# A change to a kernel

A Trainium2 kernel in Tile for eight cores. Each change is traced through the code before it is run; then its result is given, and at the end why.

## The inputs

From the reference program:

~~~python
kernel_name = 'mk_adaln_d1_jaxref_r8_807a4a'
~~~

The reference program's inputs, by name, type and shape, before any split over the cores:

~~~text
L0_attn_x: bfloat16 [16, 256, 128]
L0_attn_W_Q: bfloat16 [128, 128]
L0_attn_W_K: bfloat16 [128, 128]
L0_attn_W_V: bfloat16 [128, 128]
L0_attn_W_O: bfloat16 [128, 128]
L0_ffn_ln_w: bfloat16 [128]
L0_ffn_Wg: bfloat16 [128, 8]
L0_ffn_bg: bfloat16 [8]
L0_ffn_W1a: bfloat16 [8, 128, 512]
L0_ffn_b1a: bfloat16 [8, 512]
L0_ffn_W1b: bfloat16 [8, 128, 512]
L0_ffn_b1b: bfloat16 [8, 512]
L0_ffn_W2: bfloat16 [8, 512, 128]
L0_ffn_b2: bfloat16 [8, 128]
L0_c: bfloat16 [16, 128]
L0_wmod: bfloat16 [128, 768]
~~~

## The kernel

This version passes the check below.

~~~python
from contextlib import ExitStack
import numpy as np
import ml_dtypes
import concourse.bass as bass
import concourse.tile as tile
from concourse import mybir
F32, BF, F16 = mybir.dt.float32, mybir.dt.bfloat16, mybir.dt.float16
A = mybir.AluOpType
AX = mybir.AxisListType
AF = mybir.ActivationFunctionType
def input_shard_spec():
    eight = ("core_a", "core_b", "hbm")
    return {"L0_attn_x": (eight, None, None), "L0_c": (eight, None)}
def _tables():
    theta = 1.0 / 10000.0 ** (np.arange(0, 8, 2, dtype=np.float32) / 8)
    ang = np.outer(np.arange(256, dtype=np.float32), theta)
    ang = np.concatenate([ang, ang], -1)
    cos, sin = np.cos(ang).T, np.sin(ang).T
    tq = np.concatenate([cos, sin, cos, sin], 0)
    tk = np.concatenate([cos, cos, sin, sin], 0)
    return np.stack([np.tile(tq, (4, 1)), np.tile(tk, (4, 1))], 1).astype(np.float16)
def _selections():
    ident = np.eye(128, dtype=np.float32)
    flip = np.zeros((8, 8), np.float32)
    for i in range(4):
        flip[i + 4, i] = -1.0
        flip[i, i + 4] = 1.0
    plain = np.eye(8, dtype=np.float32)
    sel = np.zeros((2, 128, 512), np.float32)
    for h in range(16):
        g, j = divmod(h, 4)
        c0 = g * 128 + j * 32
        for side, parts in enumerate(((plain, flip, plain, flip), (plain, plain, flip, flip))):
            for k, part in enumerate(parts):
                sel[side, 8 * h : 8 * h + 8, c0 + 8 * k : c0 + 8 * k + 8] = part
    return np.concatenate([ident, sel[0], sel[1]], 1).astype(ml_dtypes.bfloat16)
def _masks():
    big = -1e30
    k = np.arange(32)[:, None, None]
    j = np.arange(4)[None, :, None]
    n = np.arange(128)[None, None, :]
    a1 = np.where(32 * j + k > n, big, 0.0)
    rep = np.tile(np.eye(32)[:, None, :], (1, 4, 1))
    oh = np.zeros((32, 4, 128))
    for g in range(4):
        oh[g, g, :] = -1.0
    one = np.concatenate([m.reshape(32, -1) for m in (a1[:, 0:1], rep, oh, a1[:, 1:])], 1)
    a2 = np.where(n > 32 * j + k, big, 0.0).reshape(32, -1)
    tiled = np.tile(one, (4, 1))
    return np.concatenate([tiled[:, 0:768], np.tile(a2, (4, 1)), tiled[:, 768:]], 1).astype(ml_dtypes.bfloat16)
def kernel(tc: tile.TileContext, ins: dict, outs: list) -> None:
    nc = tc.nc
    x_in, out = ins["L0_attn_x"], outs[0]
    V, S, G, T = nc.vector, nc.scalar, nc.gpsimd, nc.tensor
    SCALE = float(1.0 / np.sqrt(8.0))
    SPLIT = 4
    tab_d = nc.inline_tensor(_tables(), name="rope_tables")
    sel_d = nc.inline_tensor(_selections(), name="selections")
    msk_d = nc.inline_tensor(_masks(), name="masks")
    with tc.sbuf_pool(name="const", bufs=1) as C, tc.sbuf_pool(name="work", bufs=2) as W, tc.psum_pool(
        name="ps", bufs=2
    ) as PS, ExitStack() as order:
        EN = mybir.EngineType
        order.enter_context(tc.manual_schedule(engines={EN.PE, EN.DVE, EN.Activation}))
        early = ExitStack()
        PR = early.enter_context(tc.psum_pool(name="pr", bufs=3))
        def ring(name="r"):
            return PR.tile([128, 2, 512], F32, tag="r", bufs=3, name=name)
        experts = {}
        def bank(name, dt=F32):
            return experts["pool"].tile([128, 512 if dt == F32 else 1024], dt, tag="c", bufs=6, name=name)
        def extra(dt=F32, name="m"):
            return bank(name, dt) if experts else small(dt, name)
        def small(dt=F32, name="m"):
            return PS.tile([128, 512 if dt == F32 else 1024], dt, tag="m", bufs=2, name=name)
        x = C.tile([128, 2, 2, 128], BF, name="x")
        nc.sync.dma_start(out=x[:], in_=x_in.rearrange("b (p i) d -> p b i d", i=2))
        cT = C.tile([128, 2], BF, name="cT")
        S.dma_start(out=cT[:], in_=ins["L0_c"].rearrange("b d -> d b"))
        S.preload_act_table_set("exp_and_others")
        sel = C.tile([128, 1152], BF, name="sel")
        wqkvo = C.tile([128, 4, 128], BF, name="wqkvo")
        wmod = C.tile([128, 768], BF, name="wmod")
        tab = C.tile([128, 2, 256], F16, name="tab")
        msk = C.tile([128, 1664], BF, name="msk")
        nc.sync.dma_start(out=wmod[:, 0:256], in_=ins["L0_wmod"][:, 0:256])
        nc.sync.dma_start(out=sel[:], in_=sel_d[:, :])
        nc.sync.dma_start(out=wqkvo[:, 0, :], in_=ins["L0_attn_W_Q"][:, :])
        nc.sync.dma_start(out=wqkvo[:, 1, :], in_=ins["L0_attn_W_K"][:, :])
        nc.sync.dma_start(out=tab[:], in_=tab_d[:, :, :])
        nc.sync.dma_start(out=wqkvo[:, 2, :], in_=ins["L0_attn_W_V"][:, :])
        nc.sync.dma_start(out=wqkvo[:, 3, :], in_=ins["L0_attn_W_O"][:, :])
        nc.sync.dma_start(out=msk[:, 0:1408], in_=msk_d[:, 0:1408])
        nc.sync.dma_start(out=wmod[:, 256:768], in_=ins["L0_wmod"][:, 256:768])
        rep = msk[:, 128:256].rearrange("p (g n) -> p g n", g=4)
        oh = msk[:, 256:768].rearrange("p (g n) -> p g n", g=4)
        a2 = msk[:, 768:1280].rearrange("p (j n) -> p j n", j=4)
        a1 = [msk[:, 0:128]] + [msk[:, 1280 + 128 * k : 1408 + 128 * k] for k in range(3)]
        lnw = C.tile([128, 1], BF, name="lnw")
        nc.sync.dma_start(out=lnw[:], in_=ins["L0_ffn_ln_w"].rearrange("(d one) -> d one", one=1))
        wg = C.tile([128, 8], BF, name="wg")
        nc.sync.dma_start(out=wg[:], in_=ins["L0_ffn_Wg"][:, :])
        bg = C.tile([128, 8], BF, name="bg")
        nc.sync.dma_start(out=bg[:], in_=ins["L0_ffn_bg"][:].partition_broadcast(128))
        w1a = [C.tile([128, 512], BF, name=f"w1a{e}") for e in range(8)]
        w1b = [C.tile([128, 512], BF, name=f"w1b{e}") for e in range(8)]
        w2 = [C.tile([128, 4, 128], BF, name=f"w2{e}") for e in range(8)]
        b1a = C.tile([128, 8, 4], BF, name="b1a")
        b1b = C.tile([128, 8, 4], BF, name="b1b")
        b2 = C.tile([8, 128], BF, name="b2")
        nc.sync.dma_start(out=b1a[:], in_=ins["L0_ffn_b1a"].rearrange("e (p c) -> p e c", c=4))
        nc.sync.dma_start(out=b1b[:], in_=ins["L0_ffn_b1b"].rearrange("e (p c) -> p e c", c=4))
        nc.sync.dma_start(out=b2[:], in_=ins["L0_ffn_b2"][:, :])
        for e in range(8):
            nc.sync.dma_start(out=w1a[e][:], in_=ins["L0_ffn_W1a"][e])
            nc.sync.dma_start(out=w1b[e][:], in_=ins["L0_ffn_W1b"][e])
            nc.sync.dma_start(out=w2[e][:], in_=ins["L0_ffn_W2"][e].rearrange("(p c) d -> p c d", c=4))
        nc.sync.dma_start(out=msk[:, 1408:1664], in_=msk_d[:, 1408:1664])
        wz = C.tile([128, 512], BF, name="wz")
        V.memset(wz[:], 0.0)
        pwz = small(name="pwz")
        def warm(p, n):
            for _ in range(n):
                T.matmul(p[:, 0:512], wz[:, 0:128], wz[:], start=True, stop=True, skip_group_check=True)
        warm(pwz, 8)
        ident = sel[:, 0:128]
        id16 = C.tile([128, 128], F16, name="id16")
        zero = C.tile([128, 1], F32, name="zero")
        one16 = C.tile([128, 1], F16, name="one16")
        V.memset(one16[:], 1.0)
        va = [C.tile([128, 2, 16, 9], F16, name=f"va{b}") for b in range(2)]
        mz = [[C.tile([128, 256], BF, name=f"mz{b}{h}") for h in range(2)] for b in range(2)]
        for b in range(2):
            for h in range(2):
                G.memset(mz[b][h][:], 0.0)
            G.memset(va[b][:], 1.0)
        st = C.tile([128, 2, 2, 6], F32, name="st")
        mv = C.tile([128, 2, 2, 2], F32, name="mv")
        z = [C.tile([128, 2, 128], F16, name=f"z{b}") for b in range(2)]
        mhalf = C.tile([128, 2], F32, name="mhalf")
        biast = C.tile([128, 1], F32, name="biast")
        BIAS = float(72.0 / SCALE)
        V.memset(biast[:], BIAS)
        V.memset(mhalf[:], -0.5)
        def rsqrt(dst, src, eps):
            V.tensor_scalar_add(dst, src, float(eps))
            G.tensor_tensor(dst, dst, mhalf[:], A.pow)
        def ln1(b):
            rs = C.tile([128, 2], F32, name=f"rs{b}")
            for i in range(2):
                V.bn_stats(st[:, b, i, :], x[:, b, i, :])
            yield
            for i in range(2):
                V.bn_aggr(mv[:, b, i, :], st[:, b, i, :])
            yield
            rsqrt(rs[:], mv[:, b, :, 1], 1e-5)
            yield
            for i in range(2):
                V.tensor_scalar(z[b][:, i, :], x[:, b, i, :], mv[:, b, i, 0:1], rs[:, i : i + 1], A.subtract, A.mult)
                yield
        n0, n1 = ln1(0), ln1(1)
        cs = C.tile([128, 2], F32, name="cs")
        sc = C.tile([128, 2], F16, name="sc")
        scb = C.tile([128, 2, 128], F16, name="scb")
        mT = C.tile([128, 4], F32, name="modT")
        S.activation(cs[:], cT[:], AF.Exp, scale=-1.0)
        next(n0)
        next(n0)
        V.tensor_scalar_add(cs[:], cs[:], 1.0)
        next(n0)
        V.reciprocal(cs[:], cs[:])
        next(n1)
        V.tensor_mul(sc[:], cs[:], cT[:])
        G.tensor_copy(scb[:], sc[:].unsqueeze(2).to_broadcast([128, 2, 128]))
        next(n1)
        V.tensor_copy(id16[:], ident)
        next(n1)
        pm = small(name="pm")
        for k in range(2):
            T.matmul(pm[:, 2 * k : 2 * k + 2], wmod[:, k * 128 : (k + 1) * 128], sc[:], start=k == 0, stop=k == 1, skip_group_check=True)
        next(n0)
        next(n0)
        V.tensor_copy(mT[:, 0:2], pm[:, 0:2])
        V.tensor_scalar_add(mT[:, 2:4], pm[:, 2:4], 1.0)
        warm(pwz, 1)
        next(n1)
        wqk = C.tile([128, 2, 512], BF, name="wqk")
        wv = C.tile([128, 128], BF, name="wv")
        woT = C.tile([128, 128], F32, name="woT")
        def weights():
            p = ring("pw")
            for i in range(2):
                T.matmul(p[:, i, :], wqkvo[:, i, :], sel[:, 128 + 512 * i : 640 + 512 * i], start=True, stop=True)
            S.copy(wqk[:, 0, :], p[:, 0, :])
            S.copy(wqk[:, 1, :], p[:, 1, :])
            pvo = small(name="pvo")
            T.matmul(pvo[:, 0:128], wqkvo[:, 2, :], ident, start=True, stop=False, skip_group_check=True)
            T.matmul(pvo[:, 128:256], wqkvo[:, 3, :], ident, start=False, stop=True, skip_group_check=True)
            S.copy(wv[:], pvo[:, 0:128])
            S.copy(woT[:], pvo[:, 128:256])
        h1 = [C.tile([128, 256], F16, name=f"h1{b}") for b in range(2)]
        qt = [C.tile([128, 4, 256], F16, name=f"qt{b}") for b in range(2)]
        kt = [C.tile([128, 4, 256], F16, name=f"kt{b}") for b in range(2)]
        def h1_of(b):
            pz = small(F16, "pz")
            for i in range(2):
                T.transpose(pz[:, i * 128 : (i + 1) * 128], z[b][:, i, :], id16[:])
            dst = h1[b][:].rearrange("d (p i) -> d i p", i=2)
            src = pz[:, 0:256].rearrange("d (i p) -> d i p", i=2)
            if b == 0:
                V.tensor_scalar(dst, src, mT[:, 2 + b : 3 + b], mT[:, b : b + 1], A.mult, A.add)
            else:
                S.activation(dst, src, AF.Identity, bias=mT[:, b : b + 1], scale=mT[:, 2 + b : 3 + b])
        def proj(b, side):
            p = ring("pqk")
            for g in range(4):
                T.matmul(p[:, g // 2, (g % 2) * 256 : (g % 2) * 256 + 256], wqk[:, side, g * 128 : (g + 1) * 128], h1[b][:], start=g % 2 == 0, stop=g % 2 == 1, skip_group_check=True)
            return p[:].rearrange("p k (g s) -> p (k g) s", g=2)
        def tabb(side, lo, hi):
            return tab[:, side : side + 1, lo:hi].to_broadcast([128, 4, hi - lo])
        def rope(dst, src, side, lo, hi):
            V.tensor_tensor(dst[:, :, lo:hi], src[:, :, lo:hi], tabb(side, lo, hi), A.mult)
        def p1_mm(b, h):
            slot = ring("p1")
            warm(slot[:, 0, :], 3 * (b + h == 0))
            for i in range(2):
                at = [slot[:, jj, :].rearrange("p (g i t) -> p g i t", g=4, i=2)[:, :, i, :] for jj in range(2)]
                for g in range(4):
                    for jj in range(2):
                        r = slice(64 * h + 32 * jj, 64 * h + 32 * jj + 32)
                        T.matmul(at[jj][:, g, :], qt[b][r, g, i * 128 : (i + 1) * 128], kt[b][r, g, 0:64], start=i + g == 0, stop=i == 1 and g == 3, skip_group_check=True)
                for c in range(2 - 2 * i):
                    for jj in range(2):
                        r = slice(64 * h + 32 * jj, 64 * h + 32 * jj + 32)
                        T.matmul(at[jj][:, :, 32 * c : 32 * c + 32], a1[c][r, :], rep[r, :, :], start=False, stop=False, skip_group_check=True)
            return slot
        def p1_max(b, h, slot):
            dst = mz[b][h][:].rearrange("p (j k) -> p j k", j=4)[:, 2 * h : 2 * h + 2, 0:8]
            V.tensor_reduce(dst, slot[:].rearrange("p b (k t) -> p b k t", k=8), AX.X, A.max)
        mrow = [[C.tile([128, 2, 128], BF, name=f"mrow{b}{h}") for h in range(2)] for b in range(2)]
        def m_rows(b, h, bias, src=None, act=False):
            pt = small(BF, "pt")
            for i in range(2):
                T.transpose(pt[:, i * 128 : (i + 1) * 128], mz[b][h if src is None else src][:].rearrange("p (c i) -> p i c", i=2)[:, i, :], ident)
            r = slice(64 * h, 64 * h + 64)
            src_ = pt[r, 0:256].rearrange("p (i s) -> p i s", i=2)
            if act:
                S.activation(mrow[b][h][r, :, :], src_, AF.Identity, bias=biast[r, :])
            else:
                V.tensor_scalar_add(mrow[b][h][r, :, :], src_, bias)
        def p1_true(b):
            for i in range(2):
                for tb in range(i + 1):
                    for j in range(4):
                        p = bank("p1")
                        r = slice(32 * j, 32 * j + 32)
                        for g in range(4):
                            T.matmul(p[:, g * 128 : (g + 1) * 128], qt[b][r, g, i * 128 : (i + 1) * 128], kt[b][r, g, tb * 128 : (tb + 1) * 128], start=g == 0, stop=g == 3 and tb != i, skip_group_check=True)
                        if tb == i:
                            for jt in range(4):
                                T.matmul(p[:].rearrange("p (g n) -> p g n", g=4)[:, :, 32 * jt : 32 * jt + 32], a1[jt][r, :], rep[r, :, :], start=False, stop=jt == 3, skip_group_check=True)
                        dst = mz[b][0][:].rearrange("p (j g i) -> p j g i", j=4, i=2)[:, j, 0:4, i]
                        ms = W.tile([128, 4], F32, name="ms")
                        V.tensor_reduce(ms[:], p[:].rearrange("p (g t) -> p g t", g=4), AX.X, A.max)
                        if tb == 0:
                            V.tensor_copy(dst, ms[:])
                        else:
                            V.tensor_tensor(dst, dst, ms[:], A.max)
        avs, o16 = {}, {}
        den = C.tile([128, 2, 2], F32, name="den")
        def half(b, i, tb, h, wide=True):
            if wide:
                slot = ring("p2")
                at = [slot[:, jj, :] for jj in range(2)]
            else:
                at = [bank("p2")[:] for _ in range(2)]
            for g in range(4):
                for jj in range(2):
                    r = slice(64 * h + 32 * jj, 64 * h + 32 * jj + 32)
                    T.matmul(at[jj][:, g * 128 : (g + 1) * 128], kt[b][r, g, tb * 128 : (tb + 1) * 128], qt[b][r, g, i * 128 : (i + 1) * 128], start=g == 0, stop=False, skip_group_check=True)
            for g in range(4):
                for jj in range(2):
                    r = slice(64 * h + 32 * jj, 64 * h + 32 * jj + 32)
                    T.matmul(at[jj][:, g * 128 : (g + 1) * 128], oh[r, g, :], mrow[b][h][r, i, :], start=False, stop=g == 3 and i != tb, skip_group_check=True)
            if i == tb:
                for c in range(4):
                    for jj in range(2):
                        r = slice(64 * h + 32 * jj, 64 * h + 32 * jj + 32)
                        T.matmul(at[jj].rearrange("p (g n) -> p g n", g=4)[:, :, 32 * c : 32 * c + 32], a2[r, c, :], rep[r, :, :], start=False, stop=c == 3, skip_group_check=True)
            pe = W.tile([128, 8, 128], BF, name="pe", bufs=6)
            if wide:
                S.activation(pe[:], slot[:].rearrange("p j (g s) -> p (j g) s", g=4), AF.Exp, scale=SCALE)
            else:
                for jj in range(2):
                    S.activation(pe[:, 4 * jj : 4 * jj + 4, :], at[jj].rearrange("p (g s) -> p g s", g=4), AF.Exp, scale=SCALE)
            return pe
        def av_half(b, i, tb, h, pe):
            if i + h == 0:
                avs[b] = small(name="av")
            av = avs[b][:, 144 * i : 144 * i + 144]
            for jj in range(2):
                for g in range(4):
                    hd = 4 * g + 2 * h + jj
                    T.matmul(av[:, 9 * hd : 9 * hd + 9], pe[:, 4 * jj + g, :], va[b][:, tb, hd, :], start=i + tb + h + jj + g == 0, stop=i + tb + h + jj + g == 7, skip_group_check=True)
        def evacuate(b):
            avv = avs[b][:, 0:288].rearrange("p (h k) -> p h k", k=9)
            rd = W.tile([128, 32], F32, name="rd")
            V.reciprocal(rd[:], avv[:, :, 8])
            o = W.tile([128, 32, 8], F16, name="o")
            V.tensor_tensor(o[:], avv[:, :, 0:8], rd[:].unsqueeze(2).to_broadcast([128, 32, 8]), A.mult)
            V.tensor_reduce(den[:, b, :], avv[:, :, 8].rearrange("p (i h) -> p i h", i=2), AX.X, A.max)
            o16[b] = o
        x1 = [C.tile([128, 2, 128], F32, name=f"x1{b}") for b in range(2)]
        xnT = C.tile([128, 2, 256], F16, name="xnT")
        wgt = [C.tile([128, 2, 8], F32, name=f"wgt{b}") for b in range(2)]
        w16 = [C.tile([128, 2, 8], F16, name=f"w16{b}") for b in range(2)]
        acc = [C.tile([128, 2, 128], F32, name=f"acc{b}") for b in range(2)]
        def out_t(b):
            po = small(F16, "po")
            for i in range(2):
                T.transpose(po[:, i * 128 : (i + 1) * 128], o16[b][:, 16 * i : 16 * i + 16, :].rearrange("p h k -> p (h k)"), id16[:])
            oT = W.tile([128, 256], F16, name="oT")
            yield oT
            (S.copy if b else V.tensor_copy)(oT[:], po[:, 0:256])
            yield oT
            return oT
        def out_proj(b, oT):
            ov_ = oT[:].rearrange("d (p i) -> d i p", i=2)
            px = small(name="px")
            for i in range(2):
                T.matmul(px[:, i * 128 : (i + 1) * 128], ov_[:, i, :], wo[:, b, :], start=i == 0, stop=False, skip_group_check=True)
                T.matmul(px[:, i * 128 : (i + 1) * 128], ident, x[:, b, i, :], start=False, stop=i == 1, skip_group_check=True)
            return px
        def ln2(b, px):
            pv = px[:, 0:256].rearrange("p (i d) -> p i d", i=2)
            st2 = W.tile([128, 2, 6], F32, name="st2")
            mv2 = W.tile([128, 2, 2], F32, name="mv2")
            r2 = W.tile([128, 2], F32, name="r2")
            y = W.tile([128, 2, 128], F32, name="y")
            h = W.tile([128, 2, 128], F16, name="h")
            ss = W.tile([128, 2], F32, name="ss")
            xn = W.tile([128, 2, 128], F16, name="xn")
            for i in range(2):
                V.bn_stats(st2[:, i, :], pv[:, i, :])
            for i in range(2):
                V.bn_aggr(mv2[:, i, :], st2[:, i, :])
            rsqrt(r2[:], mv2[:, :, 1], 1e-5)
            yield
            for i in range(2):
                V.scalar_tensor_tensor(y[:, i, :], pv[:, i, :], mv2[:, i, 0:1], cb1[:, b, :], A.subtract, A.mult)
            yield
            for i in range(2):
                V.scalar_tensor_tensor(h[:, i, :], y[:, i, :], r2[:, i : i + 1], sb[:, b, :], A.mult, A.add)
            yield
            for i in range(2):
                sq = W.tile([128, 128], F16, name="sq")
                V.scalar_tensor_tensor(sq[:], h[:, i, :], 1.0, h[:, i, :], A.mult, A.mult, accum_out=ss[:, i : i + 1])
            yield
            rsqrt(ss[:], ss[:], 128.0 * float(np.finfo(np.float32).eps))
            (S.copy if b else V.tensor_copy)(x1[b][:], pv)
            yield
            for i in range(2):
                V.tensor_scalar(xn[:, i, :], h[:, i, :], ss[:, i : i + 1], None, A.mult)
            yield
            pt = extra(F16, "pxn")
            for i in range(2):
                T.transpose(pt[:, i * 128 : (i + 1) * 128], xn[:, i, :], id16[:])
            yield
            if b:
                S.activation(xnT[:, b, :], pt[:, 0:256], AF.Copy, scale=lnw2[:])
            else:
                V.tensor_scalar(xnT[:, b, :], pt[:, 0:256], lnw2[:], None, A.mult)
            yield
        wT = C.tile([8, 2, 256], F16, name="wT")
        pls = {}
        def router(b):
            pl = extra(name="pl")
            pls[b] = pl
            for i in range(2):
                T.matmul(pl[:, 8 * i : 8 * i + 8], xnT[:, b, i * 128 : (i + 1) * 128], wg[:], start=i == 0, stop=False, skip_group_check=True)
            yield
            lg = W.tile([128, 2, 8], F32, name="lg")
            top = W.tile([128, 2, 8], F32, name="top")
            nv = W.tile([128, 2], F32, name="nv")
            ex = W.tile([128, 2, 8], F32, name="ex")
            V.tensor_tensor(lg[:], pl[:, 0:16].rearrange("p (i e) -> p i e", i=2), bg[:].unsqueeze(1).to_broadcast([128, 2, 8]), A.add)
            yield
            for i in range(2):
                V.max(top[:, i, :], lg[:, i, :])
            yield
            V.tensor_tensor(nv[:], top[:, :, 0], top[:, :, 1], A.add)
            yield
            V.scalar_tensor_tensor(ex[:], nv[:].unsqueeze(2).to_broadcast([128, 2, 8]), -0.5, lg[:], A.mult, A.add)
            yield
            S.activation(ex[:], ex[:], AF.Tanh, bias=zero[:])
            yield
            V.tensor_scalar(ex[:], ex[:], 0.5, 0.5, A.mult, A.add)
            yield
            for i in range(2):
                V.scalar_tensor_tensor(wgt[b][:, i, :], lg[:, i, :], top[:, i, 1:2], ex[:, i, :], A.is_ge, A.mult)
            yield
            V.tensor_copy(w16[b][:], wgt[b][:])
            yield
        def gates_t():
            pw = extra(F16, "pw")
            for b in range(2):
                for i in range(2):
                    T.transpose(pw[0:8, b * 256 + i * 128 : b * 256 + (i + 1) * 128], w16[b][:, i, :], id16[:])
            yield
            S.copy(wT[:], pw[0:8, 0:512].rearrange("e (b s) -> e b s", b=2))
            yield
        def add_bias(b):
            pb = extra(name="pb")
            for i in range(2):
                T.matmul(pb[:, i * 128 : (i + 1) * 128], wT[:, b, i * 128 : (i + 1) * 128], b2[:], start=i == 0, stop=i == 1, skip_group_check=True)
            yield
            bt = W.tile([128, 2, 128], F32, name="bt")
            S.copy(bt[:], pb[:, 0:256].rearrange("p (i d) -> p i d", i=2))
            G.tensor_tensor(acc[b][:], acc[b][:], bt[:], A.add)
            yield
        modb = C.tile([128, 2, 4, 128], F32, name="modb")
        qk1 = [C.tile([128, 4, 256], F16, name=f"qk1{k}") for k in range(2)]
        def piece(side, half_):
            p = small(name="pq")
            for k in range(2):
                g = 2 * half_ + k
                T.matmul(p[:, k * 256 : k * 256 + 256], wqk[:, side, g * 128 : (g + 1) * 128], h1[1][:], start=k == 0, stop=k == 1, skip_group_check=True)
            S.copy(qk1[side][:, 2 * half_ : 2 * half_ + 2, :], p[:].rearrange("p (g s) -> p g s", g=2))
        def modulation(b):
            pmb = small(name="pmb")
            T.matmul(pmb[:], scb[:, b, :], wmod[:, 256:768], start=True, stop=True)
            S.copy(modb[:, b, :, :], pmb[:].rearrange("p (k d) -> p k d", k=4))
        def vals(b):
            pv = small(name="pv")
            for i in range(2):
                T.matmul(pv[:, i * 128 : (i + 1) * 128], h1[b][:, i * 128 : (i + 1) * 128], wv[:], start=i == 0, stop=i == 1, skip_group_check=True)
            S.copy(va[b][:, :, :, 0:8], pv[:, 0:256].rearrange("p (q h i) -> p q h i", q=2, h=16))
        ga = C.tile([128, 2, 128], F32, name="ga")
        gb = C.tile([128, 2, 128], F32, name="gb")
        wo = C.tile([128, 2, 128], F16, name="wo")
        cb1 = C.tile([128, 2, 128], F16, name="cb1")
        sb = C.tile([128, 2, 128], F16, name="sb")
        lnw2 = C.tile([128, 1], F32, name="lnw2")
        G.tensor_scalar(lnw2[:], lnw[:], float(np.sqrt(128.0)), None, A.mult)
        def clamp(E, dst, raw, nm):
            pos = C.tile(list(dst.shape), F32, name=nm + "pos")
            hi = C.tile(list(dst.shape), F32, name=nm + "hi")
            lo = C.tile(list(dst.shape), F32, name=nm + "lo")
            E.tensor_scalar(pos[:], raw, 0.0, 0.5, A.is_ge, A.mult)
            E.tensor_scalar(hi[:], raw, 0.25, -0.25, A.max, A.add)
            E.tensor_scalar(lo[:], raw, -0.25, 0.25, A.min, A.add)
            E.tensor_scalar(pos[:], pos[:], 1.0, -0.25, A.mult, A.add)
            E.tensor_tensor(hi[:], hi[:], lo[:], A.add)
            E.tensor_tensor(dst, hi[:], pos[:], A.add)
        def gates_attn(b):
            clamp(V, ga[:, b, :], modb[:, b, 0, :], f"ga{b}")
            G.tensor_tensor(wo[:, b, :], woT[:], ga[:, b, :], A.mult)
            G.tensor_scalar(cb1[:, b, :], modb[:, b, 2, :], 1.0, None, A.add)
            G.tensor_copy(sb[:, b, :], modb[:, b, 1, :])
            clamp(G, gb[:, b, :], modb[:, b, 3, :], f"gb{b}")
        def go(n):
            pe[n] = half(*seq[n])
        def av(n):
            av_half(*seq[n], pe[n])
            b = seq[n][0]
            for _ in range(HEAT):
                T.matmul(avs[b][:, 288:512], wz[:, 0:128], wz[:, 0:224], start=False, stop=False, skip_group_check=True)
        pe = {}
        seq = [(b, i, tb, h) for b in range(2) for h in range(2) for i, tb in ((0, 0), (1, 0), (1, 1))]
        HEAT = 2
        h1_of(0)
        weights()
        next(n1)
        pq = proj(0, 0)
        h1_of(1)
        pk = proj(0, 1)
        rope(qt[0], pq, 0, 0, 128)
        rope(kt[0], pk, 1, 0, 64)
        rope(qt[0], pq, 0, 128, 256)
        piece(0, 0)
        s0 = p1_mm(0, 0)
        rope(kt[0], pk, 1, 64, 128)
        p1_max(0, 0, s0)
        s0 = p1_mm(0, 1)
        piece(0, 1)
        piece(1, 0)
        piece(1, 1)
        vals(0)
        m_rows(0, 0, BIAS, act=True)
        p1_max(0, 1, s0)
        go(0)
        rope(kt[0], pk, 1, 128, 256)
        go(1)
        m_rows(0, 1, BIAS)
        V.tensor_tensor(qt[1][:], qk1[0][:], tabb(0, 0, 256), A.mult)
        V.tensor_tensor(kt[1][:], qk1[1][:], tabb(1, 0, 256), A.mult)
        go(2)
        av(0)
        modulation(0)
        go(3)
        av(1)
        s1 = p1_mm(1, 0)
        p1_max(1, 0, s1)
        go(4)
        av(2)
        vals(1)
        gates_attn(0)
        m_rows(1, 0, BIAS)
        go(5)
        av(3)
        s1 = p1_mm(1, 1)
        p1_max(1, 1, s1)
        go(6)
        av(4)
        m_rows(1, 1, BIAS)
        go(7)
        av(5)
        evacuate(0)
        modulation(1)
        go(8)
        t0 = out_t(0)
        next(t0)
        oT0 = next(t0)
        av(6)
        l0 = ln2(0, out_proj(0, oT0))
        next(l0)
        go(9)
        av(7)
        next(l0)
        next(l0)
        next(l0)
        go(10)
        av(8)
        next(l0)
        gates_attn(1)
        go(11)
        av(9)
        next(l0)
        av(10)
        hot = ring("hot")
        def heat(n):
            for _ in range(n):
                T.matmul(hot[:, 0, :], wz[:, 0:128], wz[:], start=True, stop=True, skip_group_check=True)
        next(l0)
        next(l0)
        heat(2)
        av(11)
        S.activation(zero[:], wz[:, 0:1], AF.Silu)
        evacuate(1)
        t1_ = out_t(1)
        heat(2)
        next(t1_)
        oT1 = next(t1_)
        wgb = [[C.tile([128, 2, 128], F32, name=f"wgb{b}{k}") for k in range(1 + 2 * b)] for b in range(2)]
        t1 = [C.tile([128, 2, 128], F32, name=f"t1{b}") for b in range(2)]
        mine = [C.tile([128, 2, 128], BF, name=f"mine{b}") for b in range(2)]
        early.close()
        experts["pool"] = order.enter_context(tc.psum_pool(name="pe", bufs=6))
        def ab_mm(e, c, lo, n):
            both_ = n == 256
            if both_:
                c_ = bank("ab")
                p = c_[:, 0:n], c_[:, n : 2 * n]
            else:
                p = bank("a")[:], bank("b")[:]
            xs = xnT[:].rearrange("p b s -> p (b s)")[:, lo : lo + n]
            if lo == 0 and n == 256:
                T.matmul(p[0], wz[:, 0:128], wz[:, 0:256], start=True, stop=True, skip_group_check=True)
            T.matmul(p[0], w1a[e][:].rearrange("p (f c) -> p c f", c=4)[:, c, :], xs, start=True, stop=not both_, skip_group_check=True)
            T.matmul(p[1], w1b[e][:].rearrange("p (f c) -> p c f", c=4)[:, c, :], xs, start=not both_, stop=True, skip_group_check=True)
            return p
        def ab_glu(p, e, c, n, keep=None, between=(), m=0):
            s_ = W.tile([128, 512], F16, name="s_", bufs=4)
            S.activation(s_[:, 0:n], p[0], AF.Silu, bias=b1a[:, e, c : c + 1])
            for f in between:
                f()
            u_ = W.tile([128, 512], F16, name="u_", bufs=8) if keep is None else keep[m % 2][c]
            V.scalar_tensor_tensor(u_[:, 0:n], p[1], b1b[:, e, c : c + 1], s_[:, 0:n], A.add, A.mult)
            return u_
        def gate_rows(b, e, k):
            G.tensor_tensor(wgb[b][k][:], gb[:, b : b + 1, :].to_broadcast([128, 2, 128]), wgt[b][:, :, e : e + 1].to_broadcast([128, 2, 128]), A.mult)
        def residual(b):
            G.tensor_tensor(t1[b][:], acc[b][:], gb[:, b : b + 1, :].to_broadcast([128, 2, 128]), A.mult)
            G.tensor_tensor(t1[b][:], t1[b][:], x1[b][:], A.add)
        def down(py, e, us, bs, cs_):
            nt = 2 * len(bs)
            for q in range(nt):
                for c in cs_:
                    T.matmul(py[:, q * 128 : (q + 1) * 128], us[c][:, q * 128 : (q + 1) * 128], w2[e][:, c, :], start=q + c == 0, stop=q == nt - 1 and c == 3, skip_group_check=True)
        ready = {}
        def close(b):
            V.tensor_tensor(mine[b][:], ready[b][:], t1[b][:], A.add)
        def gate(e, py, bs, k, act):
            b = bs[k]
            src = py[:, 256 * k : 256 * k + 256].rearrange("p (i d) -> p i d", i=2)
            first_ = e == 0 and b == 0 or e == SPLIT and b == 1
            yw = acc[b] if first_ else W.tile([128, 2, 128], F32, name="yw", bufs=7)
            kind = ends.get((e, b))
            if kind is not None:
                V.tensor_tensor(yw[:], src, wgb[b][kind][:], A.mult)
                if kind == 0:
                    ready[b] = yw
                    if b:
                        close(b)
                else:
                    (V if kind == 1 else G).tensor_tensor(t1[b][:], t1[b][:], yw[:], A.add)
                return
            if act:
                for i in range(2):
                    S.activation(yw[:, i, :], src[:, i, :], AF.Copy, scale=wgt[b][:, i, e : e + 1])
            else:
                V.tensor_tensor(yw[:], src, wgt[b][:, :, e : e + 1].to_broadcast([128, 2, 128]), A.mult)
            if not first_:
                G.tensor_tensor(acc[b][:], acc[b][:], yw[:], A.add)
        carry = [[C.tile([128, 256], F16, name=f"carry{m}{c}") for c in range(4)] for m in range(2)]
        steps = [(e, 0, 256, (0,)) for e in range(SPLIT)] + [(e, 0, 512, (0, 1)) for e in range(SPLIT, 8)] + [(e, 256, 256, (1,)) for e in range(SPLIT)]
        us = {}
        def slots(lo, hi, hooks, begun=()):
            begun = list(begun)
            pys = {}
            for k in range(lo, hi):
                m, c = divmod(k, 4)
                e, at, n, bs = steps[m]
                p = begun.pop(0) if begun else ab_mm(e, c, at, n)
                us[k] = ab_glu(p, e, c, n, carry if m >= SPLIT - 2 and m < SPLIT else None, hooks.get((k, 0), ()), m)
                if k >= 4:
                    finish_step((k - 4) // 4, (k % 4,), pys)
                for f in hooks.get((k, 1), ()):
                    f()
                for d in (k - 7, k - 9):
                    if d >= 0 and d % 4 == 0 and (d == k - 9) == (len(steps[d // 4][3]) == 2):
                        gates_of(d // 4, pys, True)
            if hi == 4 * len(steps):
                for q in (0, 2):
                    finish_step(len(steps) - 1, (q, q + 1), pys)
                gates_of(len(steps) - 1, pys, True)
        def finish_step(m, cs_, pys):
            e, at, n, bs = steps[m]
            if cs_[0] == 0:
                pys[m] = small(name="py")
            for _ in range({0: 3, 1: 2}.get(m, 0)):
                if cs_[0]:
                    T.matmul(pys[m][:, 256:512], wz[:, 0:128], wz[:, 0:256], start=False, stop=False, skip_group_check=True)
            down(pys[m], e, {c: us[4 * m + c] for c in cs_}, bs, cs_)
            if cs_[-1] == 3:
                gates_of(m, pys, False)
        def on_act(m, k):
            return len(steps[m][3]) == 2 and k == 1 or len(steps[m][3]) == 1 and (m % 2 == 0 or m < SPLIT)
        def gates_of(m, pys, act):
            e, at, n, bs = steps[m]
            for k in range(len(bs)):
                if on_act(m, k) and (e, bs[k]) not in ends:
                    if act:
                        gate(e, pys[m], bs, k, True)
                elif not act:
                    gate(e, pys[m], bs, k, False)
        ends = {(7, 0): 0, (SPLIT - 3, 1): 2, (SPLIT - 2, 1): 1, (SPLIT - 1, 1): 0}
        flag = C.tile([1, 1], mybir.dt.int32, name="flag")
        bad = C.tile([128, 4], F16, name="bad")
        def unsafe():
            T.matmul(pls[0][0:1, 16:20], one16[:], bad[:], start=False, stop=True, skip_group_check=True)
            yield
            V.tensor_reduce(flag[:], pls[0][0:1, 16:20], AX.X, A.max)
            yield
        def ahead(n):
            return [ab_mm(0, c, 0, 256) for c in range(n)]
        def step(g):
            return lambda: next(g)
        begun = ahead(1)
        V.tensor_scalar(bad[:], den[:].rearrange("p b i -> p (b i)"), 1e36, None, A.is_gt)
        L, R0, R1, U = (step(g) for g in (ln2(1, out_proj(1, oT1)), router(0), router(1), unsafe()))
        R0()
        U()
        slots(
            0,
            16,
            {
                (0, 1): [L],
                (1, 0): [L],
                (1, 1): [L, R0, L],
                (2, 0): [R0, U],
                (2, 1): [L, R0],
                (3, 0): [R0],
                (3, 1): [R0],
                (4, 0): [L],
                (4, 1): [R0],
                (5, 0): [R0],
                (5, 1): [R0],
                (6, 1): [L],
                (7, 1): [L],
                (10, 1): [R1],
                (11, 1): [R1],
                (12, 0): [R1],
                (12, 1): [R1],
                (13, 0): [R1],
                (13, 1): [R1],
                (14, 1): [R1],
                (15, 0): [R1],
                (15, 1): [R1],
            },
            begun,
        )
        every = [C.tile([128, 8, 256], BF, name=f"every{b}") for b in range(2)]
        ov = out.rearrange("(r b) (p i) d -> b p r (i d)", b=2, i=2)
        def finish(cc):
            def send(b):
                cc.remote_dma_broadcast_einops(every[b][:], mine[b][:].rearrange("p i d -> p (i d)"), remote_sem=cc.sems[b], repeat="R p f -> S p R f")
            G1, B0, B1 = step(gates_t()), step(add_bias(0)), step(add_bias(1))
            slots(
                16,
                48,
                {
                    (17, 1): [G1],
                    (18, 1): [G1],
                    (20, 1): [lambda: gate_rows(0, 7, 0)],
                    (21, 1): [B0],
                    (22, 1): [B0],
                    (26, 1): [B1],
                    (27, 1): [B1],
                    (32, 1): [lambda: residual(0)],
                    (38, 1): [lambda: close(0), lambda: send(0)],
                    (37, 1): [lambda: gate_rows(1, SPLIT - 1, 0), lambda: gate_rows(1, SPLIT - 2, 1), lambda: gate_rows(1, SPLIT - 3, 2)],
                    (40, 1): [lambda: residual(1)],
                },
            )
            send(1)
        with tc.collective(replica_groups=[list(range(8))], shared_outs=[every[0][:], every[1][:]], sems=2) as cc:
            reg = nc.values_load(flag[0:1, 0:1], min_val=0, max_val=512)
            with tc.If(reg == 0, preferred_fallthrough_block=True) as safe:
                finish(cc)
            with safe.Else():
                for b in range(2):
                    p1_true(b)
                    for h in range(2):
                        m_rows(b, h, 0.0, 0)
                    for h in range(2):
                        for i, tb in ((0, 0), (1, 0), (1, 1)):
                            av_half(b, i, tb, h, half(b, i, tb, h, False))
                    evacuate(b)
                    for g in (ln2(b, out_proj(b, list(out_t(b))[-1])), router(b)):
                        for _ in g:
                            pass
                slots(0, 16, {})
                finish(cc)
            for b in range(2):
                cc.wait_inc(cc.sems[b], 16, acquire=[every[b][:]])
        for b in range(2):
            for k in range(2):
                (nc.sync, nc.scalar)[k * b].dma_start(out=ov[b, :, 4 * k : 4 * k + 4], in_=every[b][:, 4 * k : 4 * k + 4, :])
~~~

## The check

Each version is built for the chip and then run in the instruction-level simulator with its race detector on. The run must end, and the outputs must be finite and agree with the reference within bounds. A version can fail by a data race, a semaphore race, a deadlock, NaN or inf, wrong values, a read of memory that it has not written, or a refusal by the build. The simulator fills memory that was never written with NaN and refuses most reads of bytes that still belong to an earlier tile. Tile gives a tile its slot at its first write; tiles of one tag take their slots in the order in which the code first writes them, while other ready work may be reordered; a deadlock over slots is found when the kernel is built.

## Change 1, to the kernel above

~~~diff
--- before.py
+++ after.py
@@ -176,23 +176,21 @@
         V.tensor_copy(id16[:], ident)
         next(n1)
         pm = small(name="pm")
+        wqk = C.tile([128, 2, 512], BF, name="wqk")
+        wv = C.tile([128, 128], BF, name="wv")
+        woT = C.tile([128, 128], F32, name="woT")
+        pw = ring("pw")
+        def weights(i):
+            T.matmul(pw[:, i, :], wqkvo[:, i, :], sel[:, 128 + 512 * i : 640 + 512 * i], start=True, stop=True)
+            S.copy(wqk[:, i, :], pw[:, i, :])
         for k in range(2):
             T.matmul(pm[:, 2 * k : 2 * k + 2], wmod[:, k * 128 : (k + 1) * 128], sc[:], start=k == 0, stop=k == 1, skip_group_check=True)
         next(n0)
         next(n0)
         V.tensor_copy(mT[:, 0:2], pm[:, 0:2])
         V.tensor_scalar_add(mT[:, 2:4], pm[:, 2:4], 1.0)
-        warm(pwz, 1)
-        next(n1)
-        wqk = C.tile([128, 2, 512], BF, name="wqk")
-        wv = C.tile([128, 128], BF, name="wv")
-        woT = C.tile([128, 128], F32, name="woT")
-        def weights():
-            p = ring("pw")
-            for i in range(2):
-                T.matmul(p[:, i, :], wqkvo[:, i, :], sel[:, 128 + 512 * i : 640 + 512 * i], start=True, stop=True)
-            S.copy(wqk[:, 0, :], p[:, 0, :])
-            S.copy(wqk[:, 1, :], p[:, 1, :])
+        weights(0)
+        def output_weights():
             pvo = small(name="pvo")
             T.matmul(pvo[:, 0:128], wqkvo[:, 2, :], ident, start=True, stop=False, skip_group_check=True)
             T.matmul(pvo[:, 128:256], wqkvo[:, 3, :], ident, start=False, stop=True, skip_group_check=True)
@@ -222,7 +220,7 @@
             V.tensor_tensor(dst[:, :, lo:hi], src[:, :, lo:hi], tabb(side, lo, hi), A.mult)
         def p1_mm(b, h):
             slot = ring("p1")
-            warm(slot[:, 0, :], 3 * (b + h == 0))
+            warm(slot[:, 0, :], 2 * (b + h == 0))
             for i in range(2):
                 at = [slot[:, jj, :].rearrange("p (g i t) -> p g i t", g=4, i=2)[:, :, i, :] for jj in range(2)]
                 for g in range(4):
@@ -422,6 +420,7 @@
         qk1 = [C.tile([128, 4, 256], F16, name=f"qk1{k}") for k in range(2)]
         def piece(side, half_):
             p = small(name="pq")
+            warm(p, 2 if (side, half_) == (0, 1) else 0)
             for k in range(2):
                 g = 2 * half_ + k
                 T.matmul(p[:, k * 256 : k * 256 + 256], wqk[:, side, g * 128 : (g + 1) * 128], h1[1][:], start=k == 0, stop=k == 1, skip_group_check=True)
@@ -469,12 +468,14 @@
         seq = [(b, i, tb, h) for b in range(2) for h in range(2) for i, tb in ((0, 0), (1, 0), (1, 1))]
         HEAT = 2
         h1_of(0)
-        weights()
+        weights(1)
+        next(n1)
         next(n1)
         pq = proj(0, 0)
         h1_of(1)
+        rope(qt[0], pq, 0, 0, 128)
         pk = proj(0, 1)
-        rope(qt[0], pq, 0, 0, 128)
+        output_weights()
         rope(kt[0], pk, 1, 0, 64)
         rope(qt[0], pq, 0, 128, 256)
         piece(0, 0)
@@ -483,33 +484,33 @@
         p1_max(0, 0, s0)
         s0 = p1_mm(0, 1)
         piece(0, 1)
-        piece(1, 0)
-        piece(1, 1)
-        vals(0)
         m_rows(0, 0, BIAS, act=True)
         p1_max(0, 1, s0)
+        piece(1, 0)
         go(0)
         rope(kt[0], pk, 1, 128, 256)
+        piece(1, 1)
+        m_rows(0, 1, BIAS)
         go(1)
-        m_rows(0, 1, BIAS)
         V.tensor_tensor(qt[1][:], qk1[0][:], tabb(0, 0, 256), A.mult)
         V.tensor_tensor(kt[1][:], qk1[1][:], tabb(1, 0, 256), A.mult)
+        vals(0)
         go(2)
+        modulation(0)
         av(0)
-        modulation(0)
+        s1 = p1_mm(1, 0)
+        p1_max(1, 0, s1)
         go(3)
         av(1)
-        s1 = p1_mm(1, 0)
-        p1_max(1, 0, s1)
+        gates_attn(0)
         go(4)
         av(2)
-        vals(1)
-        gates_attn(0)
         m_rows(1, 0, BIAS)
+        s1 = p1_mm(1, 1)
+        p1_max(1, 1, s1)
         go(5)
         av(3)
-        s1 = p1_mm(1, 1)
-        p1_max(1, 1, s1)
+        vals(1)
         go(6)
         av(4)
         m_rows(1, 1, BIAS)
@@ -518,23 +519,23 @@
         evacuate(0)
         modulation(1)
         go(8)
+        av(6)
         t0 = out_t(0)
         next(t0)
         oT0 = next(t0)
-        av(6)
-        l0 = ln2(0, out_proj(0, oT0))
-        next(l0)
         go(9)
         av(7)
-        next(l0)
-        next(l0)
+        l0 = ln2(0, out_proj(0, oT0))
         next(l0)
         go(10)
         av(8)
         next(l0)
+        next(l0)
+        next(l0)
         gates_attn(1)
         go(11)
         av(9)
+        next(l0)
         next(l0)
         av(10)
         hot = ring("hot")
~~~

### Trace

1. The diff, hunk by hunk.
 - Setup: `wqk`, `wv`, `woT` are declared earlier. `weights()` becomes `weights(i)` over one ring tile `pw`. `warm(pwz, 1)` and one `next(n1)` go, and `weights(0)` is called after `mT`. The V/O part becomes `output_weights()`, with its tag-m tile `pvo`.
 - `p1_mm`: three warm matmuls become two, in ring bank 0.
 - `piece`: two warm matmuls for (0, 1), in its tag-m bank.
 - Start of the schedule: `weights(1)`, two `next(n1)`, the first `rope` of q before `proj(0, 1)`, and `output_weights()` after it.
 - Middle: `piece(1, 0)`, `piece(1, 1)`, `vals(0)`, `m_rows(0, 1)`, `modulation(0)`, `p1_mm(1, 0)`, `gates_attn(0)`, `p1_mm(1, 1)`, `vals(1)` move.
 - End: `av(6)` moves before `out_t(0)`, `out_proj(0)` moves after `av(7)`, and the `next(l0)` calls are redistributed.

2. Generator counts. `ln1` yields five times: stats, aggr, rsqrt, z for i=0, z for i=1. n1 gets three calls before `pm` and two after `weights(1)`, five in all, so `z[1]` is whole before `h1_of(1)`. n0 still gets 3 + 2 before `h1_of(0)`. `ln2` gets 1 after `out_proj`, 3 after `av(8)`, 2 after `av(9)`, then the two unchanged calls: eight, the number of its yields. No stage is dropped and no StopIteration occurs.

3. Names and writers. Does any read of `wqk`, `wv` or `woT` come before its write?
 - `weights(0)` copies `wqk[:, 0, :]`; `proj(0, 0)` is the first reader of side 0. `weights(1)` copies side 1 before `proj(0, 1)`.
 - `wv` and `woT` are copied in `output_weights()`, before `vals(0)` and before `gates_attn(0)` multiplies `woT`.
 - `weights(0)` reads `sel` and `wqkvo[:, 0, :]`, both loaded by DMAs issued above it.
 
 Every read has an earlier writer under the same name.

4. `pw` has two banks: 2 x 512 fp32 is 4 KiB, and index i selects one 2 KiB bank. `weights(0)` writes bank 0 with `start=True`, and ScalarE reads it. `weights(1)` writes bank 1 later. The Trainium skill's PSUM page makes the collision unit bank x quadrant, so the two halves do not meet, and each copy waits on its own matmul.

5. Ring tag, three slots. First writes run: pw, pq, pk, p1(0,0), p1(0,1), go0, go1, go2, p1(1,0), go3, go4, p1(1,1), go5 and on.
 - p1(0,0) needs one slot: `pw` ends with the copy in `weights(1)`, earlier on ScalarE.
 - p1(0,1) takes pq's slot after `rope(qt[0], pq, 0, 128, 256)`, earlier on VectorE.
 - At go0, `pk` is still to be read by `rope(kt[0], pk, 1, 128, 256)`. Is that a cycle? p1(0,0)'s slot is free after `p1_max(0, 0, s0)`. Even if pk's slot were wanted, that rope on VectorE follows only p1 maxima and waits on nothing from go0.
 - p1(1,0) needs one of {go0, pk, p1(0,1)} gone. All of their readers precede it: exp0, the rope and the max.
 - go3 needs exp1, and go4 needs exp2 or p1(1,0)'s max. p1(1,1) needs p1(1,0)'s max or exp3; go5 is alike.
 
 Each released reader lies earlier on its own queue.

6. Tag m, two slots, up to av0: pwz, pm, pz0, pz1, pvo, piece00, piece01, pt00, piece10, piece11, pt01, vals0, pmb0, av0.
 - pz0: `pwz` has no later access now that `warm(pwz, 1)` is gone.
 - pvo needs pz0 read (VectorE h1). piece01 needs the pvo copies. piece10 needs the piece01 copy, which precedes the `mrow` activation on ScalarE. piece11 needs pt00's activation.
 - pt01 needs piece10's copy, before exp0. vals0 needs piece11's copy or pt01's VectorE add, and pmb0 needs the other of the two or vals0's copy. av0 needs vals0's copy.
 
 VectorE there runs p1_max(0,0), p1_max(0,1), rope k 128:256, m_rows(0,1) add, qt[1], kt[1]. The add waits only on the transpose, so pmb0 does not loop back.

7. After av0 only one m slot rotates: pmb0, pt(1,0), vals1, pt(1,1), pmb1. Each reader (S.copy, V add, S.copy, V add) comes before the next first write, on queues that hold nothing later in front of it. pmb1 can also use av0's slot after `evacuate(0)`.

8. The move of `av(6)`: it allocates av1 before `out_t(0)`. Live then are pmb1, ended by its copy, and av0, ended by `evacuate(0)`. av1 takes one and `po` the other; px follows po after `V.tensor_copy(oT...)`. From there both m slots are held, by av1 and px. Does any m tile want a slot before px ends? px ends in stage 5 (`x1[b]` copy), which now falls after `av(9)`. Between `out_proj` and there lie stage 1, go10, av8, stages 2 to 4, gates_attn(1), go11 and av9: ring and SBUF only. `pxn` comes in stage 7, after stage 5. `po` of batch 1 then waits for pxn's read or `evacuate(1)`. The pair does not lock.

9. Data order of the middle part.
 - `m_rows(0, 1)` reads `mz[0][1]` after `p1_max(0, 1, s0)`, and go3 uses it.
 - go2 reads kt 128:256, written by the rope before go1.
 - qt[1] and kt[1] follow all four pieces; p1(1,0) follows both.
 - `gates_attn(0)` reads `modb[:, 0]` from `modulation(0)`, whose copy sits after exp2 on ScalarE.
 - av(0) follows `vals(0)`. `vals(1)` precedes `av(6)`, the first reader of `va[1]`.
 - `out_proj(0)` needs `wo`, and stages 2 and 3 need `cb1` and `sb`, all GpSimd writes of `gates_attn(0)`, tracked as dependencies.
 - Each kept tile has its producer earlier in the code.

10. W tiles: `pe` has six buffers. go6 needs av(0), go8 needs av(2), go9 av(3), go11 av(5); each is earlier on TensorE. `oT` and the `ln2` tiles keep their counts.

11. Warm matmuls in `piece(0, 1)`: `p[:, 0:512]` is written with zeros and all bits set. Does k=1, which has `start=False`, add onto anything? k=0 has `start=True`, which by the Trainium skill's PSUM page clears the bits of the whole bank over the quadrants; k=1 then overwrites 256:512. The same zeros precede `p1_mm`, where each bank has its own start at i+g == 0 for both jj. Values do not change. HEAT after `av(6)` writes columns 288:512 only, never read.

12. Queue cycle check over the three fixed orders. ScalarE: piece00, piece01, mrow00, piece10, exp0, piece11, exp1, vals0, exp2, mod0, exp3, exp4, exp5, vals1, exp6. TensorE feeds these in the same order. VectorE is needed by TensorE for mz00 before pt00, mz01 before pt01, and kt[1] before p1(1,0); all precede in VectorE's order. No wait points forward.

13. Weighing: no fault was found on any schedule. The riskiest new access is av1 taking a slot before `out_t(0)` and sharing the two m slots with px; stage 5's `x1` copy preceding stage 7's `pxn` closes it. The bytes computed are the same as before, so the forecast is that the build finds no slot cycle and the outputs agree.

Verdict before the run: it passes the check (chance of passing: 92 in 100).

### Result

The version passed the check.

## Why change 1 passed

A near version read memory that it had not written, or went out of bounds:

~~~text
concourse.bass_interp.WorkerFailure: Worker process crashed during simulation: 1 (exit code 1), 2 (exit code 1), 3 (exit code 1), 4 (exit code 1), 5 (exit code 1), 6 (exit code 1), 7 (exit code 1), 8 (exit code 1)
Worker 1 raised RuntimeError: Attempt to read data for sbuf tensor xnT_273 (id: 81) accessed memory that's uninitialized
(The other workers' errors are in this exception's `raised`, and on stderr.)
~~~

From that version to this one:

~~~diff
--- before.py
+++ after.py
@@ -544,4 +544,5 @@
                 T.matmul(hot[:, 0, :], wz[:, 0:128], wz[:], start=True, stop=True, skip_group_check=True)
         next(l0)
+        next(l0)
         heat(2)
         av(11)
~~~

The tightest place is the redistributed `next(l0)` calls. `ln2` yields eight times, and the write of `xnT[:, b, :]` comes only just before the eighth. This version calls `next(l0)` once after `out_proj(0, oT0)`, three times after `av(8)`, twice after `av(9)` and twice after `heat` is defined: 1 + 3 + 2 + 2 = 8. The kernel before the change also made eight calls (1 + 3 + 1 + 1 + 2).

The near version has one `next(l0)` fewer before `heat(2)`, so seven. The generator stops after the transposes into `pxn`, and batch 0's `xnT` is never written. The message names `xnT_273` as uninitialized. The reader is not named; likely it is the matmul in `begun = ahead(1)`, whose `xs` covers columns 0:256, ahead of `router(0)`.

The rule comes from the code and the message: a Python generator emits a stage only when it is advanced, and the simulator refuses most reads of bytes never written.

The other risks close in the code. `z[1]` gets all five `next(n1)` calls before `h1_of(1)`. `av(6)` now holds one of the two m slots early, but px ends with the `x1` copy in stage 5, before `pxn` wants a slot in stage 7.

The trace in hindsight. The forecast was right. Step 2 decided it, counting eight `next(l0)` calls against eight yields; step 8 closed the slot risk. Step 5 is false in "p1(1,0) needs one of {go0, pk, p1(0,1)} gone": go0, go1 and go2 are first written before it and fill the three slots, so it needs one of their exps to end, and all three precede it. Step 5 also says the rope "follows only p1 maxima"; other ropes, such as `rope(kt[0], pk, 1, 64, 128)`, precede it too, and none needs go0. Step 8's "ring and SBUF only" is loose: av8 and av9 write av1, an m tile that already holds its slot, and stages 1 and 2 read px, but no new m tile is first written there. The result shows that the build found no deadlock over slots; it does not confirm each single order that steps 5 to 8 state, and no chip run is shown.

To carry over. When a reordering moves calls that advance a generator, count the calls against its yields, and check that the stage writing a tile is reached before that tile's first reader.
